# A change to a kernel

A Trainium2 kernel in raw Bass. Each change is traced through the code before it is run; then its result is given, and at the end why.

## The inputs

From the reference program:

~~~python
kernel_name = 'mk_hybrid_d1_jaxref_r8_2d2a67'
~~~

The reference program's inputs, by name, type and shape:

~~~text
L0_attn_a_q: float32 [16, 512, 128]
L0_attn_a_Wq: float32 [128, 128]
L0_attn_a_Wk: float32 [128, 128]
L0_attn_a_Wv: float32 [128, 128]
L0_attn_a_Wo: float32 [128, 128]
L0_attn_a_gamma: float32 [16]
L0_attn_b_norm_weight: float32 [128]
L0_attn_b_Lambda_re: float32 [32]
L0_attn_b_Lambda_im: float32 [32]
L0_attn_b_log_step: float32 [32]
L0_attn_b_B_re: float32 [32, 128]
L0_attn_b_B_im: float32 [32, 128]
L0_attn_b_C_re: float32 [128, 32]
L0_attn_b_C_im: float32 [128, 32]
L0_attn_b_D: float32 [128]
L0_ffn_ln_w: float32 [128]
L0_ffn_ln_b: float32 [128]
L0_ffn_Wqkv: float32 [1536, 128]
L0_ffn_Wout_l: float32 [128, 512]
L0_ffn_rt_q: float32 [1, 128]
L0_ffn_rt_kv: float32 [1, 128]
L0_ffn_gamma: float32 [128]
L0_ffn_Wq: float32 [512, 128]
L0_ffn_Wkv: float32 [1024, 128]
L0_ffn_Wout_h: float32 [128, 512]
L0_ffn_null_kv: float32 [2, 8, 64]
L0_ffn_null_q: float32 [128]
~~~

## The kernel

This version passes the check below. Parts that the changes do not touch are left out, as marked.

~~~python
from contextlib import ExitStack
import numpy as np
import concourse.bass as bass
from concourse import mybir
F32 = mybir.dt.float32
BF16 = mybir.dt.bfloat16
ALU = mybir.AluOpType
ACT = mybir.ActivationFunctionType
AX = mybir.AxisListType.X
P = 128
B, S, E = 16, 512, 128
NT = S // P
T = B * NT
BANK = 512
RH, RD = 16, 8
HEADS = [(u % 4) * 4 + u // 4 for u in range(RH)]
RCOLS = sum(P * (t + 1) for t in range(NT))
RDIAG = [P * t for t in range(NT)]
RREST = [0, 2 * BANK - P, 2 * BANK, BANK]
H, DH, W = 8, 64, 64
HP = H // 2
NQ, NKV = 64, 128
ITERS = 50
FETCH = 9.0 / 8.0
UNITS = 2 * NT
HU = H // 2
# ... lines 27 to 52 left out
def wait(e, sem, v):
    if isinstance(v, int) and v <= 0:
        return
    e.wait_ge(sem, v)
# ... lines 57 to 64 left out
class Semaphores:
    def __init__(self, nc, ctx, prefix):
        self.nc, self.ctx, self.prefix, self.sems = nc, ctx, prefix, []
    def __call__(self, name):
        self.sems.append(self.ctx.enter_context(self.nc.semaphore(self.prefix + name)))
        return self.sems[-1]
    def end(self):
        with self.nc.Block() as block:
            @block.gpsimd
            def _(pool):
                for s in self.sems:
                    pool.sem_clear(s)
class Chain:
    def __init__(self, e, sem):
        self.e, self.sem, self.n = e, sem, 0
    def __call__(self, ins):
        self.n += 1
        ins.then_inc(self.sem, 1)
        self.e.wait_ge(self.sem, self.n)
def stage_rbf(nc, K, A):
    with ExitStack() as ctx:
        sb = lambda n, s, d=F32: ctx.enter_context(nc.sbuf_tensor("r_" + n, s, d))
        ps = lambda n, s, d=F32: ctx.enter_context(nc.psum_tensor("r_" + n, s, d))
        sem = Semaphores(nc, ctx, "r_")
        HH = RH // 2
        HALF = S // 2
# ... lines 91 to 95 left out
        part = sb("part", [P, 2, 3, S], BF16)
        rest = sb("rest", [P, 2, S])
        npart = sb("npart", [P, 3, HALF], BF16)
        nrest = sb("nrest", [P, HALF])
        ones = sb("ones", [3, HH, S], BF16)
        ops = [sb(n, [P, 2, HH, S], BF16) for n in ("qs", "ks")]
        vp = sb("vp", [P, 2, NT, 4, 160])
        pr = sb("pr", [P, RING, 2, RCOLS])
        ot = sb("ot", [P, S])
        st = sb("st", [P, T, 6])
        rstd = sb("rstd", [P, T])
        cap = sb("cap", [P, RH, P], BF16)
# ... lines 108 to 114 stand in the diff
        s_ini = sem("ini")
        s_sd = sem("sd")
        s_one = sem("one")
        s_zero = sem("zero")
        s_z = sem("z")
        s_mp = sem("mp")
        s_me = sem("me")
# ... lines 122 to 124 left out
        s_p3 = sem("p3")
        s_on = sem("on")
        s_wm = sem("wm")
        s_wn = sem("wn")
        s_early = [sem(f"early{c}") for c in range(HH // 2)]
        s_ld = [sem("ld0"), sem("ld1")]
# ... lines 131 to 135 left out
        s_mv = sem("mv")
        s_pv = sem("pv")
        s_ot = sem("ot")
        s_wo = sem("wo")
        s_xa = sem("xa")
# ... lines 141 to 149 stand in the diff
        ROWS = NORMS + 6
        MAIN = 16 * sum(len(v) for v in SLOTS)
        SIDE = 16 * 4
        READS = 16 * 4
        PIECES = (((3, 0),), ((3, 1), (2, 0)), ((2, 1), (1, 0)), ((1, 1), (0, 1)))
        rows_d = nc.dram_tensor("rbf_rows", [2, ROWS, 2, HH, S], BF16, kind="Internal").ap()
# ... lines 156 to 163 stand in the diff
        def _(sp):
# ... lines 165 to 170 stand in the diff
                for e in range(2):
# ... lines 172 to 177 stand in the diff
                    for slot, n, which in SLOTS[o]:
                        src = part[:, o, which, :].unsqueeze(1)
                        if n > 1:
# ... lines 181 to 187 stand in the diff
                    for c in range(HH // 2):
                        for e in range(2):
# ... lines 190 to 220 stand in the diff
            def use(b, k):
                wait(pe, s_me, USES * b + k)
                if k == 0:
                    pe.wait_ge(s_z, b + 1)
                    for j in range(NT):
                        mm = nc.tensor.transpose(misc[:, j * P:(j + 1) * P], z[:, j, :], K["ident"][:])
                elif k < 3:
                    mm = nc.tensor.matmul(misc[:], K[("wq", "wk")[k - 1]][:], zt[:], start=True, stop=True)
                elif k == 3:
                    pe.wait_ge(s_sq, 2 * b + 2)
                    for o in range(2):
                        for half in range(2):
# ... lines 233 to 241 left out
            def diagonal(b, par, w):
                n = PAIRS * b + w
                if b == 0 and w % 2 == 0:
                    pe.wait_ge(s_early[w // 2], 16 * 4)
                if w == 0:
                    pe.wait_ge(s_ld[par], loaded(b))
# ... lines 248 to 265 left out
            def values(b, par, q, piece):
                if piece == 0:
                    pe.wait_ge(s_mv, PAIRS * b + 2 * q + 2)
                    if q == 0:
                        pe.wait_ge(s_me, USES * (b + 1))
                        wait(pe, s_ot, b)
                for t, on in PIECES[piece]:
                    at, n, q0 = (RDIAG[t], P, P * t) if on else (RREST[t], P * t, 0)
                    for g in range(4):
                        mm = nc.tensor.matmul(acc[32 * g:32 * g + 32, q0:q0 + n], vp[:, par, t, g, 32 * q:32 * q + 32],
                                              pr[:, (PAIRS * b + 2 * q + g // 2) % RING, g % 2, at:at + n],
                                              start=(q == 0 and piece == 0), stop=(q == 3 and piece == 3),
                                              skip_group_check=True)
                if piece == 3:
                    mm.then_inc(s_pv, 1)
            def later_values(b, w, second):
                k = 2 * w + second - 6
                if k < 0:
                    b, k = b - 1, k + 2 * PAIRS
                if b >= 0:
# ... lines 286 to 292 stand in the diff
                                          start=True, stop=True)
                mm.then_inc(s_wo, 1)
# ... lines 295 to 300 stand in the diff
                    later_values(b, w, 0)
# ... lines 302 to 312 stand in the diff
        @block.scalar
        def _(act):
            for dst, src in K["first"]:
                act.dma_start(dst, src).then_inc(s_w, 16)
            def roots(tiles, done):
# ... lines 318 to 323 stand in the diff
            def first_part(b, k):
                if k == 3:
                    act.wait_ge(s_mp, USES * b + k + 1)
                    wait(act, s_wn, SIDE * b)
                    dst, src = npart[:, 0, :], misc[:, 0:HALF]
                else:
                    if k == 1:
                        wait(act, s_wm, MAIN * b)
                    dst, src = part[:, k - 1, 0, :], misc[:]
                nc.scalar.activation(dst, src, ACT.Copy, scale=(None, -2.0, 1.0, 1.0)[k]).then_inc(s_p1, 1)
            def leave_values(b):
                act.wait_ge(s_pv, 4 * (b + 1))
                wait(act, s_wo, b)
                nc.scalar.activation(ot[:], acc[:], ACT.Copy).then_inc(s_ot, 1)
            def leave(b, k):
                if k in (1, 2):
                    squares(b, k - 1)
                if k in (1, 2, 3):
                    first_part(b, k)
                    return
                act.wait_ge(s_mp, USES * b + k + 1)
                if k == 0:
                    nc.scalar.activation(zt[:], misc[:], ACT.Copy).then_inc(s_me, 1)
# ... lines 347 to 352 stand in the diff
            def exps(n, e, cols, ready, done):
                h = heads[2 * (n % PAIRS) + e]
                act.wait_ge(ready, n + 1)
                nc.scalar.activation(pr[:, n % RING, e, cols], dist[:, e, cols], ACT.Exp,
# ... lines 357 to 362 stand in the diff
                for w in range(PAIRS):
                    n = PAIRS * b + w
                    wait(act, s_pv, (n - RING) // 2 + 1)
                    for e in range(2):
                        exps(n, e, slice(0, ON), s_dg, s_exd)
                    for e in range(2):
# ... lines 369 to 376 stand in the diff
            link = Chain(dve, s_ini)
            def scales(tiles):
                for t in range(tiles.start, tiles.stop):
                    ins = nc.vector.bn_stats(st[:, t, :], K["x"][:, t, :])
                link(ins)
                for t in range(tiles.start, tiles.stop):
                    ins = nc.vector.bn_aggr(K["mv"][:, t, :], st[:, t, :])
                link(ins)
            def scaled(tiles, k):
                link(nc.vector.tensor_scalar(rstd[:, tiles], K["mv"][:, tiles, 1], 1e-5, None, ALU.add))
                dve.wait_ge(s_sd, k)
                link(nc.vector.reciprocal(rstd[:, tiles], rstd[:, tiles]))
            def norm(b):
                wait(dve, s_mp, USES * (b - 1) + 1)
                for j in range(NT):
                    t = b * NT + j
                    ins = nc.vector.tensor_scalar(z[:, j, :], K["x"][:, t, :], K["mv"][:, t, 0:1],
                                                  rstd[:, t:t + 1], ALU.subtract, ALU.mult)
                ins.then_inc(s_z, 1)
            def second_rest(b, k):
                if k in (0, 4):
                    return
                src, first, left = ((misc[:], part[:, k - 1, 0, :], rest[:, k - 1, :]) if k < 3 else
                                    (misc[:, 0:HALF], npart[:, 0, :], nrest[:]))
                wait(dve, s_p3, 3 * (b - 1) + k)
                dve.wait_ge(s_p1, 3 * b + k)
                nc.vector.scalar_tensor_tensor(left, src, (None, -2.0, 1.0, 1.0)[k], first, ALU.mult,
                                               ALU.subtract).then_inc(s_me, 1)
            def residual(b):
                dve.wait_ge(s_wo, b + 1)
                xb = K["x"][:, b * NT:(b + 1) * NT, :]
                nc.vector.tensor_tensor(xb, xb, misc[:].rearrange("p (j d) -> p j d", j=NT), ALU.add).then_inc(s_xa, 1)
                dve.wait_ge(s_xa, b + 1)
                for j in range(NT):
                    ins = nc.vector.bn_stats(st[:, b * NT + j, :], K["x"][:, b * NT + j, :])
                ins.then_inc(s_bn, 1)
                dve.wait_ge(s_bn, 2 * b + 1)
                for j in range(NT):
                    ins = nc.vector.bn_aggr(K["mv"][:, b * NT + j, :], st[:, b * NT + j, :])
                ins.then_inc(s_bn, 1)
# ... lines 417 to 423 left out
            def bounded(n):
                for e in range(2):
                    lo, hi = (K[k][:, heads[2 * (n % PAIRS) + e]:heads[2 * (n % PAIRS) + e] + 1] for k in ("lo", "hi"))
                    dve.wait_ge(s_exo, 2 * n + e + 1)
                    off = pr[:, n % RING, e, ON:]
                    ins = nc.vector.tensor_scalar(off, off, hi, lo, ALU.min, ALU.max)
                ins.then_inc(s_mv, 1)
            dve.wait_ge(s_x[0], 16)
# ... lines 432 to 462 stand in the diff
                        norm(b + 2)
            residual(B - 1)
        @block.gpsimd
        def _(pool):
            nc.gpsimd.memset(vp[:], 0.0).then_inc(s_zero, 1)
            pool.wait_ge(s_z, 1)
            nc.gpsimd.memset(ones[:], 1.0).then_inc(s_one, 1)
            def split(b, k):
                pool.wait_ge(s_me, USES * b + k + 2)
                p, r = (part[:, k], rest[:, k, :]) if k < 2 else (npart[:], nrest[:])
# ... lines 473 to 484 stand in the diff
        work.close()
        sem.end()
def stage_scores(nc, K, tag):
    with ExitStack() as ctx:
        sb = lambda n, s, d=F32: ctx.enter_context(nc.sbuf_tensor(tag + "s_" + n, s, d))
        ps = lambda n, s, d=F32: ctx.enter_context(nc.psum_tensor(tag + "s_" + n, s, d))
        sem = Semaphores(nc, ctx, tag + "s_")
        yb = sb("yb", [P, 2, NT, P])
        yt = sb("yt", [P, 2, S])
        sc = sb("sc", [P, NT, 2, B])
        vy = sb("vy", [P, T])
        two = sb("two", [P, 2, T])
        tp = ps("tp", [P, 2, BANK])
        sp_ = ps("sp", [P, 2, BANK])
        rows = ps("rows", [P, BANK])
        s_d = sem("d")
        s_a = sem("a")
# ... lines 502 to 511 left out
        work = ctx.enter_context(ExitStack())
        block = work.enter_context(nc.Block())
        @block.vector
        def _(dve):
            link = Chain(dve, s_d)
            link(nc.vector.tensor_scalar(K["rstd"][:], K["mv"][:, :, 1], 1e-5, None, ALU.add))
            dve.wait_ge(s_a, 1)
# ... lines 519 to 523 left out
            dve.wait_ge(s_a, 2)
# ... lines 525 to 528 left out
            def batch(b, par):
                wait(dve, s_yc, b - 1)
                wait(dve, s_t, b - 1)
                for j in range(NT):
                    t = b * NT + j
                    ins = nc.vector.tensor_scalar(yb[:, par, j, :], K["x"][:, t, :], K["mv"][:, t, 0:1],
                                                  K["rstd"][:, bass.ds(t, 1)], ALU.subtract, ALU.mult)
                ins.then_inc(s_y, 1)
            in_pairs(dve, lambda i: [batch(2 * i + e, e) for e in range(2)])
            R = K["router_rows"]
            link(nc.vector.tensor_scalar(K["na"][:], R[0:2 * B, 0:1], float(np.log(np.float32(S))), None, ALU.add))
# ... lines 540 to 542 left out
            nc.vector.tensor_scalar(K["shift"][:], K["srow"][:], K["na"][:, 0:1], K["m"][:, 0:1],
                                    ALU.min, ALU.subtract).then_inc(s_k, 1)
            dve.wait_ge(s_l, 2)
            nc.vector.scalar_tensor_tensor(K["na"][:], K["lns"][:], K["m"][:, 0:1], R[0:2 * B, 0:1],
                                           ALU.add, ALU.add)
        @block.scalar
        def _(act):
            act.wait_ge(s_d, 1)
# ... lines 551 to 569 left out
        def _(pool):
            def batch(b, par):
                pool.wait_ge(s_y, b + 1)
                nc.gpsimd.tensor_copy(K["y"][:, bass.ds(b * NT, NT), :], yb[:, par]).then_inc(s_yc, 1)
            in_pairs(pool, lambda i: [batch(2 * i + e, e) for e in range(2)])
# ... lines 575 to 580 left out
                    mm = nc.tensor.transpose(tp[:, par, j * P:(j + 1) * P], yb[:, par, j, :], K["ident"][:])
# ... lines 582 to 596 left out
        sem.end()
def stage_light(nc, K, tag):
    with ExitStack() as ctx:
        sb = lambda n, s, d=F32: ctx.enter_context(nc.sbuf_tensor(tag + "l_" + n, s, d))
        ps = lambda n, s, d=F32: ctx.enter_context(nc.psum_tensor(tag + "l_" + n, s, d))
        sem = Semaphores(nc, ctx, tag + "l_")
        PW = P + W
# ... lines 604 to 622 left out
        pj = ps("pj", [P, BANK])
        XS, XO = 2 * P, 2 * P
        SCALE = float(DH) ** -0.5
        s_i = sem("i")
        s_z = sem("z")
        s_pp = sem("pp")
        s_pe = sem("pe")
# ... lines 630 to 637 left out
        s_pv = sem("pv")
        s_ov = sem("ov")
        s_oe = sem("oe")
        s_w = sem("w")
        s_la = sem("la")
        s_sc = sem("sc")
# ... lines 644 to 650 stand in the diff
        block = work.enter_context(nc.Block())
        def near(b, par, u, k):
            v = u + k
            if v < 0:
                return b - 1, 1 - par, v + UNITS
            if v >= UNITS:
                return b + 1, 1 - par, v - UNITS
            return b, par, v
        def exists(b, u, k):
            return not (isinstance(b, int) and (b * UNITS + u + k < 0 or b * UNITS + u + k >= B * UNITS))
        def bank(b, k):
            return (pj[:], tp[:], xa[:, 0, :], xa[:, 1, :])[k % 4 if isinstance(b, int) and b == 0 else 0]
        @block.sync
        def _(sp):
            def batch(b, par):
                sp.wait_ge(s_pe, USES * (b + 1))
                apart(sp)
                wait(sp, s_pv, UNITS * (b - 1))
                apart(sp)
                sp.dma_start(vs[0:64, par], vv[64:P, par, :, 0]).then_inc(s_vs, 16)
                sp.dma_start(vs[64:P, par], vv[0:64, par, :, 1]).then_inc(s_vs, 16)
                sp.wait_ge(s_vs, 32 * (b + 1))
                apart(sp)
            in_pairs(sp, lambda i: [batch(2 * i + e, e) for e in range(2)])
        @block.tensor
        def _(pe):
            def use(b, par, k):
                first = isinstance(b, int) and b == 0
                at = bank(b, k)
                wait(pe, s_pe, max(k - 3, min(k, 1)) if first else USES * b + k)
                if k == 0:
                    pe.wait_ge(s_z, b + 1)
                    for j in range(NT):
                        mm = nc.tensor.transpose(at[:, j * P:(j + 1) * P], z[:, j, :], K["ident"][:])
                elif k <= 2 * HP:
                    mm = nc.tensor.matmul(at, K["wqkv"][:, (k - 1) * P:k * P], xt[:], start=True, stop=True)
                else:
                    j = k - 1 - 2 * HP
                    mm = nc.tensor.matmul(at, xt[:, j * P:(j + 1) * P], K["wqkv"][:, 2 * H * DH:3 * H * DH],
                                          start=True, stop=True)
                mm.then_inc(s_pp, 1)
            def scores(b, par, u):
                n = UNITS * b + u
                i, g = u // 2, u % 2
                if u < 2:
                    pe.wait_ge(s_pe, USES * b + 1 + HP + 2 * (u + 1))
# ... lines 697 to 706 left out
                for cc in range(2):
                    c = 2 * g + cc
                    for side in range(2):
                        for e in range(2):
                            r = slice(64 * e, 64 * e + 64)
                            for w in range(2):
                                at = i * P + W * w
# ... lines 714 to 725 left out
                    nc.tensor.transpose(tp[:, k * P:(k + 1) * P], pn[:, u % 2, k * P:(k + 1) * P], K["ident"][:])
# ... lines 727 to 731 left out
            def values(b, par, u):
# ... lines 733 to 749 left out
                for half, j in ((0, i - 1), (1, i + 1)):
                    if not 0 <= j < NT:
                        continue
                    for cc in range(2):
                        rows = slice(64 * cc, 64 * cc + 64)
                        for e in range(2):
                            v = vs[rows, par, j, g, e, :] if cc == half else vv[rows, par, j, cc, g, e, :]
                            at = HU * P + e * P + half * W
# ... lines 758 to 760 left out
                mm.then_inc(s_pv, 1)
            def output(t, tpar):
                pe.wait_ge(s_oe, 2 * t + 2)
                for c in range(HP):
                    mm = nc.tensor.matmul(xa[:, 1, XO:XO + P], ot[:, tpar, c, :], K["wout_l"][:, c * P:(c + 1) * P],
                                          start=(c == 0), stop=(c == HP - 1))
                mm.then_inc(s_w, 1)
# ... lines 768 to 772 left out
            def slot(b, par, u):
# ... lines 774 to 778 left out
                if not last:
                    use(b + 1, 1 - par, EARLY[u])
                turn(b, par, u)
                if u % 2 == 0 and exists(b, u, -2):
# ... lines 783 to 789 stand in the diff
        def _(act):
            def leave(b, par, k):
                act.wait_ge(s_pp, USES * b + k + 1)
                at = bank(b, k)
                if k == 0:
                    ins = nc.scalar.activation(xt[:], at, ACT.Identity, scale=K["ln_w"][:, 0:1],
                                               bias=K["ln_b"][:, 0:1])
                elif k <= HP:
                    ins = nc.scalar.activation(qt[:, par, k - 1, :], at, ACT.Copy, scale=SCALE)
                elif k <= 2 * HP:
                    ins = nc.scalar.activation(kt[:, par, k - 1 - HP, :], at, ACT.Copy)
                else:
                    ins = nc.scalar.activation(vv[:, par, k - 1 - 2 * HP].rearrange("p c g e d -> p c g (e d)"),
                                               at.rearrange("p (g c d) -> p c g d", g=2, c=2), ACT.Copy)
                ins.then_inc(s_pe, 1)
            def leave_late(b, par, u):
                n = UNITS * b + u
                act.wait_ge(s_pv, n + 1)
                wait(act, s_oe, n - 1)
                nc.scalar.activation(late[:, u % 2, :], xa[:, 1, 0:2 * P], ACT.Copy).then_inc(s_ov, 1)
            def exps(b, par, u, heads):
# ... lines 811 to 814 left out
                for k in heads:
                    ins = nc.scalar.activation(p[:, u % 2, k, :], sm[:, u % 2, k // 2, k % 2 * PW:(k % 2 + 1) * PW],
                                               ACT.Exp, bias=nb[:, u % 2, k:k + 1], accum_out=sums[:, u % 2, k:k + 1])
                if heads[-1] == HU - 1:
                    ins.then_inc(s_ex, 1)
            def route(k):
                act.wait_ge(s_sk, k + 1)
                nc.scalar.activation(K["shift"][:], K["shift"][:], ACT.Exp, accum_out=K["sum"][:]).then_inc(s_sl, 1)
                act.wait_ge(s_sl, 2 * k + 1)
                nc.scalar.activation(K["lns"][:], K["sum"][:], ACT.Ln).then_inc(s_sl, 1)
# ... lines 825 to 828 left out
            def slot(b, par, u):
                last = isinstance(b, int) and b == B - 1
                if u == 0 and exists(b, u, -1):
                    leave(b, par, LATE[-1])
                elif LATE[u - 1] is not None and u and not last:
                    leave(b + 1, 1 - par, LATE[u - 1])
                if exists(b, u, 1):
                    exps(*near(b, par, u, 1), (0, 1))
                if exists(b, u, -1):
                    leave_late(*near(b, par, u, -1))
                if exists(b, u, 1):
# ... lines 840 to 848 stand in the diff
            def maxima(b, par, u):
                n = UNITS * b + u
                dve.wait_ge(s_sm, n + 1)
                wait(dve, s_ex, n - 1)
                nc.vector.tensor_reduce(nb[:, u % 2, :], sm[:, u % 2, :, 0:2 * PW].rearrange("p a (k c) -> p a k c", k=2),
                                        AX, ALU.max, negate=True).then_inc(s_nb, 1)
            def reciprocals(b, par, u):
                n = UNITS * b + u
# ... lines 857 to 859 left out
            def leave_turned(b, par, u):
                n = UNITS * b + u
                dve.wait_ge(s_t, n + 1)
                wait(dve, s_pv, n - 1)
                nc.vector.tensor_copy(pt[:, u % 2, 0:HU * P], tp[:])
                nc.vector.tensor_copy(pt[:, u % 2, HU * P:], xa[:, 0, XS:XS + 2 * P]).then_inc(s_pt, 1)
            def leave_values(b, par, u):
                n = UNITS * b + u
                dve.wait_ge(s_ov, n + 1)
                if u % 2 == 0:
                    wait(dve, s_w, NT * b + u // 2 - 1)
                g = u % 2
                nc.vector.tensor_tensor(ot[:, u // 2 % 2, 2 * g:2 * g + 2, :],
                                        xa[:, 0, 0:2 * P].rearrange("p (c q) -> p c q", q=P),
                                        late[:, u % 2, :].rearrange("p (c q) -> p c q", q=P), ALU.add).then_inc(s_oe, 1)
            def residual(t):
                dve.wait_ge(s_w, t + 1)
                nc.vector.tensor_tensor(K["x"][:, t, :], K["x"][:, t, :], xa[:, 1, XO:XO + P], ALU.add).then_inc(s_la, 1)
            def route_shift(k):
                wait(dve, s_sc, 2 * k)
                nc.vector.tensor_tensor(K["m"][:], K["smax"][:], K["na"][:], ALU.min).then_inc(s_sc, 1)
                dve.wait_ge(s_sc, 2 * k + 1)
                nc.vector.tensor_scalar(K["shift"][:], K["srow"][:], K["na"][:, 0:1], K["m"][:, 0:1],
                                        ALU.min, ALU.subtract).then_inc(s_sk, 1)
            def route_step(k):
# ... lines 885 to 898 stand in the diff
                    leave_values(*near(b, par, u, -1))
                if exists(b, u, 1):
                    reciprocals(*near(b, par, u, 1))
# ... lines 902 to 907 stand in the diff
        @block.gpsimd
        def _(pool):
            def scaled(b):
                wait(pool, s_pp, USES * (b - 1) + 1)
                t = bass.ds(b * NT, NT)
                nc.gpsimd.tensor_tensor(z[:], K["y"][:, t, :],
                                        K["r2"][:, t].unsqueeze(2).broadcast_to([P, NT, P]), ALU.mult).then_inc(s_z, 1)
            def normalise(b, par, u):
                n = UNITS * b + u
# ... lines 917 to 919 left out
                for cols, at in ((slice(0, P), 0), (slice(P, PW), HU * P)):
                    w = cols.stop - cols.start
                    ins = nc.gpsimd.tensor_tensor(pn[:, u % 2, at:at + HU * w].rearrange("p (k c) -> p k c", k=HU),
                                                  p[:, u % 2, :, cols], r.broadcast_to([P, HU, w]), ALU.mult)
# ... lines 924 to 929 stand in the diff
            def slot(b, par, u):
                if exists(b, u, 1):
                    normalise(*near(b, par, u, 1))
# ... lines 933 to 985 stand in the diff
    with ExitStack() as ctx:
        sb = lambda n, s, d=F32: ctx.enter_context(nc.sbuf_tensor(tag + "h_" + n, s, d))
        sem = Semaphores(nc, ctx, tag + "h_")
        GC = NQ + 1 + NKV
# ... lines 990 to 992 left out
        gt = sb("gt", [NQ + 1, 2, 2, S])
        K1 = NKV + 1
        qp = sb("qp", [P, 2, H, NQ])
# ... lines 996 to 1008 left out
        W_ = ctx.enter_context(nc.psum_tensor(tag + "h_ps", [P, 2, 4, BANK], F32))
# ... lines 1010 to 1036 left out
        SCALE = float(DH) ** -0.5
        work = ctx.enter_context(ExitStack())
        block = work.enter_context(nc.Block())
# ... lines 1040 to 1044 left out
        def _(pe):
# ... lines 1046 to 1082 left out
                    nc.tensor.transpose(W_[:, e, 2, c * P:(c + 1) * P], pr[:, e, c, 0:NKV], K["ident"][:])
                nc.tensor.transpose(W_[0:HP, e, 3, 0:P], pr[:, e, :, NKV], K["ident"][:]).then_inc(p_n, 1)
# ... lines 1085 to 1098 left out
            def output(b, e, more=True):
                pe.wait_ge(a_ot, b + 1)
                pe.wait_ge(v_v, b + 3 if more else b + 1)
                for c in range(HP):
                    mm = nc.tensor.matmul(W_[0:NQ, e, 3, 0:E], ot[:, e, c, :], K["wout_h"][:, c * E:(c + 1) * E],
                                          start=(c == 0), stop=(c == HP - 1))
                mm.then_inc(p_h, 1)
# ... lines 1106 to 1155 left out
        def _(pool):
            nc.gpsimd.memset(qp[:, 0], 0.0).then_inc(s_i, 1)
            nc.gpsimd.memset(qp[:, 1], 0.0).then_inc(s_i, 1)
            def scaled(b, e):
                wait(pool, p_g, b - 1)
                t = bass.ds(b * NT, NT)
                nc.gpsimd.tensor_tensor(yb[:, e], K["y"][:, t, :], K["rc"][:, t].unsqueeze(2).broadcast_to([P, NT, P]),
                                        ALU.mult).then_inc(s_y, 1)
            in_pairs(pool, both(scaled))
# ... lines 1165 to 1245 left out
def stage_ssm(nc, K):
    with ExitStack() as ctx:
        sb = lambda n, s, d=F32: ctx.enter_context(nc.sbuf_tensor("s_" + n, s, d))
        ps = lambda n, s, d=F32: ctx.enter_context(nc.psum_tensor("s_" + n, s, d))
        sem = Semaphores(nc, ctx, "s_")
# ... lines 1251 to 1277 left out
        s_d = sem("d")
        s_a = sem("a")
# ... lines 1280 to 1285 left out
        s_x = sem("x")
        s_r = sem("r")
        s_w = sem("w")
# ... lines 1289 to 1292 left out
        work = ctx.enter_context(ExitStack())
        block = work.enter_context(nc.Block())
# ... lines 1295 to 1313 left out
            def norm(p, par):
                wait(dve, s_un, p - 1)
                wait(dve, s_xx, p - 1)
                for e in range(2):
                    for j in range(NT):
                        t = (2 * p + e) * NT + j
                        ins = v.tensor_scalar(xn[:, par, e, j, :], K["x"][:, t, :], K["mv"][:, t, 0:1],
                                              K["rstd"][:, bass.ds(t, 1)], ALU.subtract, ALU.mult)
                ins.then_inc(s_xn, 1)
# ... lines 1323 to 1356 left out
            v.tensor_scalar(dd[:], K["ident"][:], K["ssm_d"][:, 0:1], None, ALU.mult)
# ... lines 1358 to 1426 left out
            def leave(p, par):
                act.wait_ge(s_t, p + 1)
                wait(act, s_y, p - 1)
                a(ut[:, par], tp[:], ACT.Copy, scale=K["norm_w"][:, 0:1]).then_inc(s_te, 1)
# ... lines 1431 to 1437 left out
            def scaled(p, par):
                pool.wait_ge(s_xn, p + 1)
                wait(pool, s_t, p - 1)
                t = bass.ds(2 * p * NT, 2 * NT)
                src = xn[:, par].rearrange("p e j d -> p (e j) d")
                nc.gpsimd.tensor_tensor(un[:, par].rearrange("p e j d -> p (e j) d"), src,
                                        r3[:, t].unsqueeze(2).broadcast_to([P, 2 * NT, P]), ALU.mult).then_inc(s_un, 1)
                nc.gpsimd.tensor_tensor(K["x"][:, t, :], K["x"][:, t, :], src, ALU.add).then_inc(s_xx, 1)
# ... lines 1446 to 1454 left out
        def _(pe):
# ... lines 1456 to 1460 left out
                        mm = nc.tensor.transpose(tp[:, e, j * P:(j + 1) * P], un[:, par, e, j, :], K["ident"][:])
# ... lines 1462 to 1470 left out
            def outputs(p, par):
                pe.wait_ge(s_s, 2 * p + 2)
                wait(pe, s_o, p)
                for e in range(2):
                    for j in range(NT):
                        at = slice(j * P, (j + 1) * P)
# ... lines 1477 to 1481 left out
            pe.wait_ge(s_d, 31)
            nc.tensor.transpose(xx[:, 0, 0:P], bb[:], K["ident"][:]).then_inc(s_b, 1)
            pe.wait_ge(s_a, 7)
# ... lines 1485 to 1491 left out
        sem.end()
def program(nc, A, out):
    with ExitStack() as ctx:
        sb = lambda n, s, d=F32: ctx.enter_context(nc.sbuf_tensor("k_" + n, s, d))
        K = {"x": sb("x", [P, T, E]), "mv": sb("mv", [P, T, 2])}
# ... lines 1497 to 1526 left out
        for n in ("srow", "shift"):
            K[n] = sb(n, [2 * B, S])
        K["place"] = sb("place", [P, NT, 2 * B])
        for n in ("negc", "lo", "hi"):
            K[n] = sb(n, [P, RH])
        stage_rbf(nc, K, A)
        coarse_to_fine(nc, K, "f1", True)
        stage_ssm(nc, K)
        coarse_to_fine(nc, K, "f2", False)
        stage_store(nc, K, out)
def coarse_to_fine(nc, K, tag, stats):
# ... lines 1538 to 1544 stand in the diff
        @block.sync
        def _(sp):
            o_d = out.rearrange("(t p) d -> p t d", p=P)
            for q in range(4):
                n = T // 4
                sp.dma_start(o_d[:, q * n:(q + 1) * n, :], K["x"][:, q * n:(q + 1) * n, :]).then_inc(so, 16)
            sp.wait_ge(so, 64)
def lay_out(inp):
    a = {k: np.asarray(v) for k, v in inp.items()}
    r = {}
    r["x"] = a["L0_attn_a_q"].reshape(B * S, E)
# ... lines 1556 to 1602 left out
~~~

## The check

Each version is built for the chip and then run in the instruction-level simulator with its race detector on. The run must end, and the outputs must be finite and agree with the reference within bounds. A version can fail by a data race, a semaphore race, a deadlock, NaN or inf, wrong values, a read of memory that it has not written, or a refusal by the build. The simulator fills memory that was never written with NaN and refuses most reads of bytes that still belong to an earlier tile.

## Change 1, to the kernel above

~~~diff
--- before.py
+++ after.py
@@ -108,7 +108,7 @@
         dist = ps("dist", [P, 2, 3 * BANK])
         acc = ps("acc", [P, BANK])
         misc = ps("misc", [P, BANK])
-        XQ = (0, NT, T // 4, T // 2, 3 * T // 4, T)
+        XQ = (0, NT, 2 * NT, T // 4, T // 2, 3 * T // 4, T)
         s_x = [sem(f"x{q}") for q in range(len(XQ) - 1)]
         s_w = sem("w")
         s_late = sem("late")
@@ -141,9 +141,9 @@
         s_bn = sem("bn")
         USES = 5
         PAIRS = RH // 2
-        AT = {0: 0, 1: 1, 2: 2, 3: 3, 5: 4}
+        AHEAD = {0: (1, 3), 3: (1, 4), 5: (2, 0), 6: (2, 1), 7: (2, 2)}
         OUT_AT = 4
-        NORM_AT = 6
+        NORM_AT = 3
         SLOTS = (((0, 3, 0), (3, 2, 1), (5, 1, 2)),
                  ((0, 1, 0), (1, 1, 1), (2, 1, 2), (3, 1, 0), (4, 1, 1), (5, 1, 0)))
         NORMS = 6 * RD
@@ -156,8 +156,11 @@
         work = ctx.enter_context(ExitStack())
         block = work.enter_context(nc.Block())
         heads = HEADS
-        ROOTS = 15
-        FIRST, REST = slice(0, NT), slice(NT, T)
+        ROOTS = 19
+        FIRST, SECOND, REST = slice(0, NT), slice(NT, 2 * NT), slice(2 * NT, T)
+        def ahead(b, w):
+            n, k = AHEAD.get(w, (B, 0))
+            return (b + n, k) if b + n < B and (b or n + k != 4) else None
         def loaded(b):
             return READS * (2 * (b // 2) + 1) if b % 2 == 0 else 2 * READS * (b // 2 + 1)
         @block.sync
@@ -165,6 +168,8 @@
             x_d = A["x"].rearrange("(t p) d -> p t d", p=P)
             for q in range(len(XQ) - 1):
                 t = slice(XQ[q], XQ[q + 1])
+                if q == 1:
+                    sp.wait_ge(s_w, 16 * len(K["first"]))
                 sp.dma_start(K["x"][:, t, :], x_d[:, t, :]).then_inc(s_x[q], 16)
             sp.wait_ge(s_one, 1)
             for o in range(2):
@@ -172,6 +177,11 @@
                     at = NORMS + 3 * (1 - o)
                     sp.dma_start(rows_d[o, at:at + 3, e], ones[:]).then_inc(s_on, 16)
             sp.wait_ge(s_on, 16 * 4)
+            def side_rows(b, par):
+                for e in range(2):
+                    for o in range(2):
+                        sp.dma_start(ops[o][64 * e + NORMS:64 * e + ROWS, par],
+                                     rows_d[o, NORMS:ROWS, e]).then_inc(s_ld[par], 16)
             def batch(b, par):
                 for o in range(2):
                     sp.wait_ge(s_p3, 3 * b + o + 1)
@@ -181,7 +191,15 @@
                             src = src.broadcast_to([P, n, S])
                         sp.dma_start(rows_d[o, RD * slot:RD * (slot + n)]
                                      .rearrange("(k d) e h s -> (d e h) k s", d=RD), src).then_inc(s_wm, 16)
+                sp.wait_ge(s_p3, 3 * b + 3)
+                for o in range(2):
+                    for half in range(2):
+                        at = NORMS + 3 * o
+                        r = 32 * (2 * o + half) + RH * o
+                        sp.dma_start(rows_d[o, at:at + 3, :, :, half * HALF:(half + 1) * HALF]
+                                     .rearrange("k e h s -> (e h) k s"), npart[r:r + RH]).then_inc(s_wn, 16)
                 sp.wait_ge(s_wm, MAIN * (b + 1))
+                sp.wait_ge(s_wn, SIDE * (b + 1))
                 wait(sp, s_dg, PAIRS * (b - 1))
                 wait(sp, s_of, PAIRS * (b - 1))
                 if b == 0:
@@ -190,31 +208,22 @@
                             for o in range(2):
                                 sp.dma_start(ops[o][64 * e:64 * e + NORMS, par, 2 * c:2 * c + 2],
                                              rows_d[o, 0:NORMS, e, 2 * c:2 * c + 2]).then_inc(s_early[c], 16)
+                        if c == 0:
+                            side_rows(b, par)
+                    for c in range(HH // 2):
+                        sp.wait_ge(s_early[c], 16 * 4)
                 else:
                     for e in range(2):
                         for o in range(2):
                             sp.dma_start(ops[o][64 * e:64 * e + NORMS, par],
                                          rows_d[o, 0:NORMS, e]).then_inc(s_ld[par], 16)
-                sp.wait_ge(s_p3, 3 * b + 3)
-                for o in range(2):
-                    for half in range(2):
-                        at = NORMS + 3 * o
-                        r = 32 * (2 * o + half) + RH * o
-                        sp.dma_start(rows_d[o, at:at + 3, :, :, half * HALF:(half + 1) * HALF]
-                                     .rearrange("k e h s -> (e h) k s"), npart[r:r + RH]).then_inc(s_wn, 16)
-                sp.wait_ge(s_wn, SIDE * (b + 1))
-                for e in range(2):
-                    for o in range(2):
-                        sp.dma_start(ops[o][64 * e + NORMS:64 * e + ROWS, par],
-                                     rows_d[o, NORMS:ROWS, e]).then_inc(s_ld[par], 16)
-                if b == 0:
-                    for dst, src in K["later"]:
-                        sp.dma_start(dst, src).then_inc(s_late, 16)
-                    for c in range(HH // 2):
-                        sp.wait_ge(s_early[c], 16 * 4)
+                    side_rows(b, par)
                 sp.wait_ge(s_ld[par], loaded(b))
             for b in range(B):
                 batch(b, b % 2)
+                if b == 1:
+                    for dst, src in K["later"]:
+                        sp.dma_start(dst, src).then_inc(s_late, 16)
             sp.wait_ge(s_late, 16 * len(K["later"]))
         @block.tensor
         def _(pe):
@@ -286,7 +295,7 @@
                     values(b, b % 2, k // 4, k % 4)
             def output(b, done):
                 pe.wait_ge(s_ot, b + 1)
-                wait(pe, s_me, done)
+                pe.wait_ge(s_me, done)
                 wait(pe, s_xa, b)
                 for j in range(NT):
                     mm = nc.tensor.matmul(misc[:, j * P:(j + 1) * P], ot[:, j * P:(j + 1) * P], K["wo"][:],
@@ -295,6 +304,8 @@
             pe.wait_ge(s_w, 16 * len(K["first"]))
             for k in range(USES):
                 use(0, k)
+            for k in range(3):
+                use(1, k)
             for b in range(B):
                 for w in range(PAIRS):
                     diagonal(b, b % 2, w)
@@ -302,11 +313,11 @@
                     others(b, b % 2, w)
                     later_values(b, w, 1)
                     if w == OUT_AT and b:
-                        output(b - 1, USES * (b + 1) + USES - 1 if b < B - 1 else USES * B)
-                    if w in AT and b < B - 1:
-                        if AT[w] == USES - 1:
+                        output(b - 1, min(USES * (b + 2), USES * B))
+                    if ahead(b, w):
+                        if ahead(b, w)[1] == 0:
                             wait(pe, s_xa, b)
-                        use(b + 1, AT[w])
+                        use(*ahead(b, w))
             for k in range(2 * PAIRS - 6, 2 * PAIRS):
                 values(B - 1, (B - 1) % 2, k // 4, k % 4)
             output(B - 1, USES * B)
@@ -318,6 +329,7 @@
                 act.wait_ge(s_ini, done)
                 nc.scalar.activation(rstd[:, tiles], rstd[:, tiles], ACT.Sqrt).then_inc(s_sd, 1)
             roots(FIRST, 3)
+            roots(SECOND, 7)
             def squares(b, o):
                 act.wait_ge(s_mp, USES * b + 2 + o)
                 nc.scalar.activation(sq[:, o, :], misc[:], ACT.Square).then_inc(s_sq, 1)
@@ -347,6 +359,7 @@
                 else:
                     if b == 0:
                         act.wait_ge(s_zero, 1)
+                    wait(act, s_pv, 4 * (b - 1))
                     nc.scalar.activation(vp[:, b % 2].rearrange("p j g (q c) -> p j g q c", q=4)[:, :, :, :, 0:RD],
                                          misc[:].rearrange("p (j g q d) -> p j g q d", j=NT, g=4, q=4),
                                          ACT.Copy).then_inc(s_me, 1)
@@ -357,6 +370,8 @@
                                      scale=K["negc"][:, h:h + 1]).then_inc(done, 1)
             for k in range(USES):
                 leave(0, k)
+            for k in range(3):
+                leave(1, k)
             roots(REST, ROOTS)
             nc.scalar.preload_act_table_set("natural_log_exp_and_others")
             for b in range(B):
@@ -369,8 +384,8 @@
                         exps(n, e, slice(ON, RCOLS), s_of, s_exo)
                     if w == 2 and b:
                         leave_values(b - 1)
-                    if w in AT and b < B - 1:
-                        leave(b + 1, AT[w])
+                    if ahead(b, w):
+                        leave(*ahead(b, w))
             leave_values(B - 1)
         @block.vector
         def _(dve):
@@ -432,31 +447,36 @@
             scales(FIRST)
             scaled(FIRST, 1)
             norm(0)
+            dve.wait_ge(s_x[1], 16)
+            scales(SECOND)
+            scaled(SECOND, 2)
             dve.wait_ge(s_w, 16 * len(K["first"]))
             link(nc.vector.tensor_scalar(K["negc"][:], K["gam"][:], -float(RD) ** -0.5, None, ALU.mult))
             link(nc.vector.tensor_scalar(K["lo"][:], K["gam"][:], 0.0, None, ALU.is_lt))
             nc.vector.tensor_scalar(K["hi"][:], K["lo"][:], 3e38, 1.0, ALU.mult, ALU.add).then_inc(s_cap, 1)
-            dve.wait_ge(s_x[1], 16)
-            scales(slice(NT, 3 * NT))
             second_rest(0, 1)
-            scales(slice(3 * NT, 4 * NT))
+            norm(1)
+            dve.wait_ge(s_x[2], 16)
+            scales(slice(2 * NT, 4 * NT))
             second_rest(0, 2)
-            dve.wait_ge(s_x[2], 16)
-            scales(slice(4 * NT, 6 * NT))
             second_rest(0, 3)
-            for q in (3, 4):
-                dve.wait_ge(s_x[q], 16)
-            scales(slice(6 * NT, T))
-            scaled(REST, 2)
-            norm(1)
+            dve.wait_ge(s_x[3], 16)
+            scales(slice(4 * NT, 8 * NT))
+            second_rest(1, 1)
+            dve.wait_ge(s_x[4], 16)
+            scales(slice(8 * NT, 12 * NT))
+            second_rest(1, 2)
+            dve.wait_ge(s_x[5], 16)
+            scales(slice(12 * NT, T))
+            scaled(REST, 3)
             dve.wait_ge(s_cap, 2)
             for b in range(B):
                 for w in range(PAIRS):
                     n = PAIRS * b + w
                     masked(n)
                     bounded(n)
-                    if w in AT and b < B - 1:
-                        second_rest(b + 1, AT[w])
+                    if ahead(b, w):
+                        second_rest(*ahead(b, w))
                     if w == OUT_AT and b:
                         residual(b - 1)
                     if w == NORM_AT and b < B - 2:
@@ -473,12 +493,11 @@
                 nc.gpsimd.tensor_copy(p[:, 1, :], r).then_inc(s_p2, 1)
                 pool.wait_ge(s_p2, 3 * b + k + 1)
                 nc.gpsimd.tensor_tensor(p[:, 2, :], r, p[:, 1, :], ALU.subtract).then_inc(s_p3, 1)
-            split(0, 0)
+            for k in range(3):
+                split(0, k)
             pool.wait_ge(s_cap, 1)
             nc.gpsimd.tensor_tensor(cap[:], K["later_key"][:].unsqueeze(1).broadcast_to([P, RH, P]),
                                     K["hi"][:].unsqueeze(2).broadcast_to([P, RH, P]), ALU.mult).then_inc(s_cap, 1)
-            split(0, 1)
-            split(0, 2)
             for b in range(1, B):
                 for k in range(3):
                     split(b, k)
@@ -644,7 +663,17 @@
         s_sk = sem("sk")
         s_sl = sem("sl")
         USES = 1 + 2 * HP + NT
-        RSTEPS = (1, 3, 5)
+        SEARCH = B - 4
+        R2 = 2 * B
+        LASTK = 2 * (NKV // 8) + 6
+        picks = sb("picks", [R2, S])
+        some = sb("some", [R2, S])
+        one = sb("one", [R2, S])
+        top = sb("top", [R2, 8])
+        s_tk = sem("tk")
+        s_ta = sem("ta")
+        s_to = sem("to")
+        s_tt = sem("tt")
         EARLY = (0, 2, 4, 5, 7, 8, 10, 11)
         LATE = (1, 3, None, 6, None, 9, None, 12)
         work = ctx.enter_context(ExitStack())
@@ -783,7 +812,15 @@
                     output(NT * b + u // 2 - 1, (u // 2 - 1) % 2)
                 if LATE[u] is not None and not last:
                     use(b + 1, 1 - par, LATE[u])
+            def places():
+                pe.wait_ge(s_tk, LASTK + 1)
+                pe.wait_ge(s_pe, USES * B)
+                for j in range(NT):
+                    mm = nc.tensor.transpose(pj[:, j * R2:(j + 1) * R2], some[:, j * P:(j + 1) * P],
+                                             K["ident"][0:R2, 0:R2])
+                mm.then_inc(s_tt, 1)
             in_pairs(pe, lambda i: [slot(2 * i + e, e, u) for e in range(2) for u in range(UNITS)])
+            places()
             values(B - 1, 1, UNITS - 1)
             output(T - 1, 1)
         @block.scalar
@@ -840,9 +877,14 @@
                     exps(*near(b, par, u, 1), (2, 3))
                 if not last:
                     leave(b + 1, 1 - par, EARLY[u])
-                if u in RSTEPS:
-                    route(len(RSTEPS) * b + RSTEPS.index(u))
+                if b < SEARCH and u % 2 == 0:
+                    route(4 * b + u // 2)
+                if b == SEARCH and u == 0:
+                    act.wait_ge(s_tk, 1)
+                    nc.scalar.activation(picks[:], picks[:], ACT.Exp).then_inc(s_ta, 1)
             in_pairs(act, lambda i: [slot(2 * i + e, e, u) for e in range(2) for u in range(UNITS)])
+            act.wait_ge(s_tt, 1)
+            nc.scalar.activation(K["place"][:], pj[:, 0:NT * R2].rearrange("p (j r) -> p j r", j=NT), ACT.Copy)
             leave_late(B - 1, 1, UNITS - 1)
         @block.vector
         def _(dve):
@@ -885,14 +927,42 @@
                 dve.wait_ge(s_sl, 2 * k + 2)
                 nc.vector.scalar_tensor_tensor(K["na"][:], K["lns"][:], K["m"][:, 0:1],
                                                K["router_rows"][0:2 * B, 0:1], ALU.add, ALU.add).then_inc(s_sc, 1)
+            def pick(k):
+                R = K["router_rows"]
+                half = 1 + NQ // 4
+                wait(dve, s_tk, k)
+                if k == 0:
+                    dve.wait_ge(s_sc, 8 * SEARCH)
+                    ins = nc.vector.tensor_scalar(picks[:], K["srow"][:], K["na"][:, 0:1], 0.0, ALU.subtract, ALU.min)
+                elif k == half:
+                    ins = nc.vector.tensor_scalar(some[:], picks[:], 0.0, None, ALU.is_lt)
+                elif k == LASTK - 4:
+                    ins = nc.vector.tensor_scalar(picks[:], picks[:], 0.0, None, ALU.is_lt)
+                elif k == LASTK - 3:
+                    ins = nc.vector.scalar_tensor_tensor(picks[:], some[:], R[0:R2, 3:4], picks[:], ALU.max, ALU.min)
+                elif k == LASTK - 2:
+                    dve.wait_ge(s_to, 1)
+                    ins = nc.vector.tensor_tensor_scan(some[:], one[:], picks[:], 0.0, ALU.mult, ALU.add)
+                elif k == LASTK - 1:
+                    ins = nc.vector.scalar_tensor_tensor(some[:], some[:], R[0:R2, 2:3], picks[:], ALU.subtract, ALU.mult)
+                elif k == LASTK:
+                    ins = nc.vector.tensor_scalar(some[:], some[:], R[0:R2, 1:2], None, ALU.add)
+                elif (k - (k > half)) % 2:
+                    if k == 1:
+                        dve.wait_ge(s_ta, 1)
+                    ins = nc.vector.max(top[:], picks[:])
+                else:
+                    ins = nc.vector.match_replace(picks[:], top[:], picks[:], -1.0)
+                ins.then_inc(s_tk, 1)
             maxima(0, 0, 0)
             maxima(0, 0, 1)
             reciprocals(0, 0, 0)
             def slot(b, par, u):
-                if u in RSTEPS:
-                    route_shift(len(RSTEPS) * b + RSTEPS.index(u))
-                if u - 1 in RSTEPS:
-                    route_step(len(RSTEPS) * b + RSTEPS.index(u - 1))
+                if b < SEARCH:
+                    if u % 2 == 0:
+                        route_shift(4 * b + u // 2)
+                    else:
+                        route_step(4 * b + u // 2)
                 if exists(b, u, 2):
                     maxima(*near(b, par, u, 2))
                 if exists(b, u, -1):
@@ -902,6 +972,10 @@
                 leave_turned(b, par, u)
                 if u % 2 == 0 and exists(b, u, -2):
                     residual(NT * b + u // 2 - 1)
+                n = UNITS * (b - SEARCH) + u
+                if n >= 0:
+                    for k in range(3 * n // 2, min(3 * (n + 1) // 2, LASTK + 1)):
+                        pick(k)
             in_pairs(dve, lambda i: [slot(2 * i + e, e, u) for e in range(2) for u in range(UNITS)])
             leave_values(B - 1, 1, UNITS - 1)
             residual(T - 1)
@@ -924,6 +998,7 @@
                 ins.then_inc(s_nm, 1)
             scaled(0)
             nc.gpsimd.memset(ones[:], 1.0)
+            nc.gpsimd.memset(one[:], 1.0).then_inc(s_to, 1)
             nc.gpsimd.memset(none[:], -1e9 / DH).then_inc(s_i, 1)
             scaled(1)
             normalise(0, 0, 0)
@@ -933,53 +1008,6 @@
                 if u == 5 and not (isinstance(b, int) and b >= B - 2):
                     scaled(b + 2)
             in_pairs(pool, lambda i: [slot(2 * i + e, e, u) for e in range(2) for u in range(UNITS)])
-        work.close()
-        sem.end()
-def stage_topk(nc, K, tag):
-    with ExitStack() as ctx:
-        sb = lambda n, s, d=F32: ctx.enter_context(nc.sbuf_tensor(tag + "k_" + n, s, d))
-        sem = Semaphores(nc, ctx, tag + "k_")
-        R2 = 2 * B
-        w = sb("w", [R2, S])
-        m8 = sb("m8", [R2, S])
-        one = sb("one", [R2, S])
-        top = sb("top", [R2, 8])
-        pp = ctx.enter_context(nc.psum_tensor(tag + "k_pp", [P, BANK], F32))
-        s_d, s_a, s_p, s_pl = sem("d"), sem("a"), sem("p"), sem("pl")
-        work = ctx.enter_context(ExitStack())
-        block = work.enter_context(nc.Block())
-        R = K["router_rows"]
-        @block.vector
-        def _(dve):
-            link = Chain(dve, s_d)
-            link(nc.vector.tensor_scalar(w[:], K["srow"][:], K["na"][:, 0:1], 0.0, ALU.subtract, ALU.min))
-            dve.wait_ge(s_a, 1)
-            for r in range(NKV // 8):
-                link(nc.vector.max(top[:], w[:]))
-                link(nc.vector.match_replace(w[:], top[:], w[:], -1.0))
-                if r == NQ // 8 - 1:
-                    link(nc.vector.tensor_scalar(m8[:], w[:], 0.0, None, ALU.is_lt))
-            link(nc.vector.tensor_scalar(w[:], w[:], 0.0, None, ALU.is_lt))
-            link(nc.vector.scalar_tensor_tensor(w[:], m8[:], R[0:R2, 3:4], w[:], ALU.max, ALU.min))
-            dve.wait_ge(s_pl, 1)
-            link(nc.vector.tensor_tensor_scan(m8[:], one[:], w[:], 0.0, ALU.mult, ALU.add))
-            link(nc.vector.scalar_tensor_tensor(m8[:], m8[:], R[0:R2, 2:3], w[:], ALU.subtract, ALU.mult))
-            link(nc.vector.tensor_scalar(m8[:], m8[:], R[0:R2, 1:2], None, ALU.add))
-            dve.wait_ge(s_p, 1)
-            nc.vector.tensor_copy(K["place"][:], pp[:, 0:NT * R2].rearrange("p (j r) -> p j r", j=NT))
-        @block.scalar
-        def _(act):
-            act.wait_ge(s_d, 1)
-            nc.scalar.activation(w[:], w[:], ACT.Exp).then_inc(s_a, 1)
-        @block.gpsimd
-        def _(pool):
-            nc.gpsimd.memset(one[:], 1.0).then_inc(s_pl, 1)
-        @block.tensor
-        def _(pe):
-            pe.wait_ge(s_d, 1 + 2 * (NKV // 8) + 1 + 5)
-            for j in range(NT):
-                mm = nc.tensor.transpose(pp[:, j * R2:(j + 1) * R2], m8[:, j * P:(j + 1) * P], K["ident"][0:R2, 0:R2])
-            mm.then_inc(s_p, 1)
         work.close()
         sem.end()
 def stage_heavy(nc, K, tag, stats):
@@ -1538,7 +1566,6 @@
     with nc.sbuf_tensor(tag + "_y", [P, T, E], F32) as K["y"]:
         stage_scores(nc, K, tag)
         stage_light(nc, K, tag)
-        stage_topk(nc, K, tag)
         stage_heavy(nc, K, tag, stats)
 def stage_store(nc, K, out):
     with nc.semaphore("st_out") as so, nc.Block() as block:
~~~

### Trace

**Step 1. Hunks in order.**
- `XQ` becomes 0, 4, 8, 16, 32, 48, 64, so `s_x` has six semaphores.
- `AT` becomes `AHEAD`, with pairs (batch offset, use); `NORM_AT` goes from 6 to 3.
- `ROOTS` is 19; `SECOND` and `ahead(b, w)` are new.
- Sync engine: a wait on `s_w` at q == 1, `side_rows`, the npart writes moved earlier, and `K["later"]` moved after batch 1.
- TensorE: `use(1, 0..2)` joins the prologue, the argument of `output` changes, and `ahead` selects the in-loop uses of `misc`.
- ScalarE: `roots(SECOND, 7)`, a wait on `s_pv` before the `vp` write, `leave(1, 0..2)`, and `ahead`.
- VectorE: a new prologue with `norm(1)`, `second_rest(1, 1)` and `second_rest(1, 2)`, then `ahead`.
- GpSimd: the three splits of batch 0 run before `cap`.
- `stage_light`: router search in batches 0 to 11, `pick(k)` on VectorE, `places` in `pj`, and buffers `picks`, `some`, `one`, `top`; `stage_topk` goes.

**Step 2. The x pieces and the link count.** Does `ROOTS` match? `scales(FIRST)` gives 2, and the add in `scaled` gives 3, which is `roots(FIRST, 3)`. The reciprocal gives 4, `scales(SECOND)` 6, the add 7 (matching `roots(SECOND, 7)`), and the reciprocal 8. `negc` and `lo` give 10. Four more `scales` calls give 18, and the add in `scaled(REST, 3)` gives 19, equal to `ROOTS`. The tile ranges 8..16, 16..32, 32..48 and 48..64 match `s_x[2]` to `s_x[5]`.

**Step 3. Sync engine counts.** In batch 0 the early reads put 64 on each `s_early[c]`, and `side_rows(0, 0)` puts 4 × 16 = 64 on `s_ld[0]`; `loaded(0)` = 64 × 1. Batch 1 adds 64 + 64 to `s_ld[1]`; `loaded(1)` = 128. Batch 2 brings `s_ld[0]` to 192; `loaded(2)` = 64 × 3. Side rows are read back only after `sp.wait_ge(s_wn, SIDE * (b + 1))`, the full count that the Trainium skill's DMA page asks for before a dependent DMA. These counts agree.

**Step 4. Prologue reuse of single buffers.** `norm(1)` rewrites `z` after `wait(dve, s_mp, USES * (b - 1) + 1)`, which is 1, the transpose of batch 0. `zt` is rewritten by `leave(1, 0)` after `s_mp` 6, which comes behind all five uses of batch 0 on the in-order TensorE. `part` is rewritten by `first_part(1, 1)` after `s_wm` 144. `rest` is protected by `s_p3` at 1 and 2. No overlap is visible there.

**Step 5. Which uses does `ahead` issue?** The line is `return (b + n, k) if b + n < B and (b or n + k != 4) else None`, where n is the offset from `AHEAD`. For b = 0 the second test is `n + k != 4`.
- w = 0: (1, 3), sum 4, returns None.
- w = 3: (1, 4), sum 5, returns (1, 4).
- w = 5: (2, 0), sum 2, returned.
- w = 6: (2, 1), sum 3, returned.
- w = 7: (2, 2), sum 4, returns None.

For a middle b such as 6, `b` is truthy, so all five come back: (7, 3), (7, 4), (8, 0), (8, 1), (8, 2). For b = 15, none.

Is the missing (1, 3) issued by the prologue? TensorE has `for k in range(3): use(1, k)`, that is k = 0, 1, 2. ScalarE has the same range for `leave(1, k)`. VectorE has `second_rest(1, 1)` and `second_rest(1, 2)`. None covers use 3 of batch 1. Use (2, 2) is likewise skipped at b = 0, and b = 1 starts at (2, 3).

**Step 6. Does the gap only lose work, or does it block?** `use(b, k)` begins with `wait(pe, s_me, USES * b + k)`. At b = 0, w = 3 TensorE reaches `use(1, 4)` and waits for `s_me` of 9. The increments of `s_me` in the printed lines are one each from `leave` with k = 0 and 4 and from `second_rest` with k = 1, 2, 3. Batch 0 gives 5. Batch 1 gives k = 0, 1, 2, so the count is 8. The ninth would be `second_rest(1, 3)`, which VectorE never issues.

Could another increment supply it? ScalarE's next `s_me` increment is in `leave(1, 4)`, behind `act.wait_ge(s_mp, USES * b + k + 1)`, a wait for 10. TensorE has raised `s_mp` once per use, 8 in total, and its next use is the blocked one. GpSimd waits in `split(1, 2)` for `s_me` of 5 + 2 + 2 = 9. The sync engine then waits for `s_p3` of 6, which needs that split. TensorE, ScalarE and GpSimd all depend on the absent use. Lines 233 to 241 are left out; they hold the rest of `use`, and TensorE never enters it for (1, 3). The wait cannot be met.

**Step 7. Can something fail earlier in the run?** Before w = 3 of batch 0 the kernel runs the prologue, whose counts closed in steps 2 to 4, and three pairs of `diagonal` and `others`, whose code is unchanged. Their loads wait on `s_early` and `s_ld[0]`, both reached in step 3. The `cap` tensor is still written after `s_cap` 1 and before VectorE's `dve.wait_ge(s_cap, 2)`. The new wait on `s_pv` in `leave(1, 4)` is 0 and is skipped.

**Step 8. The router search.** `route(4 * b + u // 2)` runs for 12 batches of 4, or 48 steps, so `s_sc` ends at 96 = `8 * SEARCH`. `LASTK` = 2 × 16 + 6 = 38. `half` = 17, so 1..16 are eight max and replace pairs and 18..33 eight more; 34 to 38 are the closing operations. Slot n issues k from 3n // 2 up, so 32 slots cover 0..38. `places` waits for `s_tk` 39 and for `s_pe` complete before it writes `pj`. `one` is written by GpSimd before `s_to`. These orders hold.

**Step 9. Build question.** `b < SEARCH` and the `range` built from `n` need an integer `b`. The body of `in_pairs` lies in left-out lines, so this is not decided here. The three new [32, 512] buffers take 2 KiB per partition each, and the total of `stage_light` cannot be formed from the printed lines.

**Step 10. Weighing.** The certain fault is in `ahead`: at b = 0 the test `n + k != 4` discards (1, 3), which no prologue issues. TensorE then waits for `s_me` 9 with only 8 increments possible, on every schedule. The skipped (2, 2) would give the same kind of stall later. A build refusal through `in_pairs` stays only possible. The forecast is a hang in `stage_rbf`, during the first batch.

Verdict before the run: it deadlocks (chance of passing: 3 in 100).

### Result

The version deadlocked.

~~~text
DeadlockException: Deadlock detected!
simulate(): machine quiescent with 50 timeline(s) still parked — deadlock:
  core 0 I-120: parked on SemWait { wait: SyncWait { sync_type: semaphore, id: 118, ant_name: Some("r_p3"), wait_mode: sem_ge_imm, wait_value: Some(6), wait_reg: None }, receive_overhead_ns: 0 }
  core 0 I-5046: parked on SemWait { wait: SyncWait { sync_type: semaphore, id: 113, ant_name: Some("r_mp"), wait_mode: sem_ge_imm, wait_value: Some(10), wait_reg: None }, receive_overhead_ns: 8 }
  core 0 I-6645: parked on SemWait { wait: SyncWait { sync_type: semaphore, id: 130, ant_name: Some("r_exd"), wait_mode: sem_ge_imm, wait_value: Some(9), wait_reg: None }, receive_overhead_ns: 7 }
[cut]
~~~

## Trying a fix

Steps 5 and 6 found this fault. "r_p3" 6 is the sync engine in batch 1, "r_mp" 10 is `leave(1, 4)`, and "r_exd" 9 is likely VectorE in `masked(4)`. The list is cut before TensorE's own entry. `ahead` must return (1, 3) and (2, 2) at b = 0.

~~~diff
--- before.py
+++ after.py
@@ -161,5 +161,5 @@
         def ahead(b, w):
             n, k = AHEAD.get(w, (B, 0))
-            return (b + n, k) if b + n < B and (b or n + k != 4) else None
+            return (b + n, k) if b + n < B else None
         def loaded(b):
             return READS * (2 * (b // 2) + 1) if b % 2 == 0 else 2 * READS * (b // 2 + 1)
~~~

TensorE, ScalarE and VectorE ask the same `ahead`, so (1, 3) runs at w = 0 and (2, 2) at w = 7. Then `s_me` reaches 10 before `output(0, 15)` is prepared, and 15 by w = 4 of batch 1. Each use is issued once up to (15, 4), 80 in all. The remaining risk is a race in left-out lines, or a fault in `stage_light` that the hang hid; its counts closed in step 8, and the build has already passed. Chance of passing: 88 in 100.

The patched version passed the check.

The pass bears out that the exception in `ahead` was the fault: the dropped use (1, 3) caused the hang shown, and the dropped use (2, 2) would have caused a later one. It also shows that nothing else in the change fails this check; the patched version was not run on a chip. The patch cures the fault: it removes only the first-batch exception, adds no wait and gives up no part of the change. Linking `r_exd` 9 to `masked(4)` rested on left-out lines. One test serves TensorE, ScalarE and VectorE, the engines that handle the uses, and GpSimd and the sync engine already loop over every batch, so no other place needs mending.

## Why change 1 failed

The rule comes from the code: a wait needs as many increments as it names, so each use of `misc` has to be issued once on every engine that handles it. Before the change the prologue issued all five uses of batch 0, and `AT` issued all five of batch `b + 1` with no exception for a first trip. A chip would hang too (not run): the Trainium skill's page on debugging hangs lists unsatisfiable semaphore waits as a cause.

The trace in hindsight. Steps 5 and 6 decided it, and both hold. The message confirms the waits that step 6 derived for ScalarE and, through the sync engine, for the third split of batch 1. Step 6's count of 8 for `s_mp` rests on left-out lines, since the increment in `use` is not printed; the parked ScalarE wait agrees with it. The second gap, (2, 2), is real in the failing code, was never reached, and is absent from the patched version. Step 9's doubt about `in_pairs` and space is settled for the build and simulator: the patched version keeps those lines. The same pass bears out the counts of steps 2, 3 and 8.

To carry over. When a table of pipelined steps, its conditions or the prologue before it change, list every (batch, step) pair issued by prologue and loop together, and check that each appears once on every engine that handles that step before comparing the next wait with its increments.
